# A change to a kernel

A Trainium2 kernel in raw Bass. Each change is traced through the code before it is run; then its result is given, and at the end why.

## The inputs

From the reference program:

~~~python
kernel_name = 'mk_prb_d1_jaxref_r4_1e4857'
~~~

The reference program's inputs, by name, type and shape:

~~~text
L0_attn_x: float32 [16, 512, 256]
L0_attn_Wk: float32 [256, 256]
L0_attn_bk: float32 [256]
L0_attn_Wq: float32 [256, 256]
L0_attn_bq: float32 [256]
L0_attn_Wv: float32 [256, 256]
L0_attn_bv: float32 [256]
L0_ffn_W_r: float32 [256, 256]
L0_ffn_W_k: float32 [256, 256]
L0_ffn_W_v: float32 [256, 256]
L0_ffn_mu_r: float32 [256]
L0_ffn_mu_k: float32 [256]
~~~

## The kernel

This version passes the check below. Lines that stand in the diff are not repeated here, as marked.

~~~python
from concourse import mybir
from contextlib import ExitStack
def attention_and_channel_mix_kernel(nc, x, Wk, bk, Wq, bq, Wv, bv, Wr, Wkf, Wvf, mu_r, mu_k, out):
    F32 = mybir.dt.float32
    F32R = mybir.dt.float32r
    ALU = mybir.AluOpType
    ACT = mybir.ActivationFunctionType
    AX = mybir.AxisListType
    B, S, D = x.shape
    P = 128
    NT = S // P
    NC = D // P
    EPS = 1e-5
# ... lines 14 to 20 stand in the diff
    PROB_TILES = ((3,), (2, 0), (1,))
# ... lines 22 to 35 stand in the diff
            return ctx.enter_context(nc.sbuf_tensor(name, shape, dt))
        def sem(name):
            return ctx.enter_context(nc.semaphore(name))
        x_all = sb("x_all", [P, B, NT, D])
        xn = sb("xn", [P, NT, D])
        xT = sb("xT", [P, NC, S + 2])
        x_hi, x_lo = sb("x_hi", [P, NC, S], F32R), sb("x_lo", [P, NC, S], F32R)
        x_first, t_first = sb("x_first", [P, NC, P]), sb("t_first", [P, NC, P])
        diff = sb("diff", [P, NC, S])
        mixk, mixr = sb("mixk", [P, NC, S]), sb("mixr", [P, NC, S])
# ... lines 46 to 86 stand in the diff
        b_loaded = {n: sem(f"b_loaded_{n}") for n in ("q", "k", "v")}
# ... lines 88 to 94 stand in the diff
        diff_ready = sem("diff_ready")
        mixk_ready, mixk_hi_ready, mixk_lo_ready = sem("mixk_ready"), sem("mixk_hi_ready"), sem("mixk_lo_ready")
        mixr_ready, mixr_hi_ready, mixr_lo_ready = sem("mixr_ready"), sem("mixr_hi_ready"), sem("mixr_lo_ready")
        t_ready, t_hi_ready, t_lo_ready = sem("t_ready"), sem("t_hi_ready"), sem("t_lo_ready")
        v_ready, v_hi_ready, v_lo_ready = sem("v_ready"), sem("v_hi_ready"), sem("v_lo_ready")
        masked = sem("masked")
# ... lines 101 to 117 stand in the diff
        W_SCALE = {"m": 1.0, "v": 1.0, "kf": 1.0, "r": 1.0, "vf": 0.5}
        def by_chunk(n):
            return psum[:, W_BANK[n], :].rearrange("p (c o) -> p c o", o=D)
        block = ctx.enter_context(nc.Block())
        x_v = x.rearrange("b (t p) d -> b p t d", p=P)
        out_v = out.rearrange("b (t p) d -> b p t d", p=P)
        @block.sync
        def _(sp):
            for h in range(2):
                sp.dma_start(x_all[:, 0, 2 * h:2 * h + 2, :], x_v[0, :, 2 * h:2 * h + 2, :]).then_inc(x0_loaded[h], 16)
            def load_w(n, w_in):
                sp.dma_start(raw[n][:, :, :], w_in.rearrange("(o p) c -> p o c", p=P)).then_inc(w_loaded[n], 16)
            load_w("kf", Wkf)
            load_w("v", Wv)
# ... lines 132 to 157 stand in the diff
            def three_passes(dst, parts):
                for n, ((s_hi, s_lo), (m_hi, m_lo)) in enumerate(parts):
                    nc.tensor.matmul(dst, s_hi, m_hi, start=(n == 0), stop=False)
                    nc.tensor.matmul(dst, s_hi, m_lo, start=False, stop=False)
                    last = nc.tensor.matmul(dst, s_lo, m_hi, start=False, stop=(n == len(parts) - 1))
# ... lines 163 to 192 stand in the diff
                    if i % 2 == 1:
                        last.then_inc(v_ready, 1)
            def transpose_w(n):
                for c in range(NC):
                    for o in range(NC):
                        last = nc.tensor.transpose(psum[:, W_BANK[n], c * D + o * P:c * D + (o + 1) * P],
                                                   raw[n][:, o, c * P:(c + 1) * P], ident[:, :])
                last.then_inc(w_ready, 1)
            pe.wait_ge(zeroed, 1)
            for _ in range(WARM_UP):
                nc.tensor.matmul(psum[:, 7, 0:2 * P], probs[:, 0:P], probs[:, 0:2 * P], start=True, stop=True)
            pe.wait_ge(consts_ready, 4)
            pe.wait_ge(w_loaded["kf"], 16)
            transpose_w("kf")
            pe.wait_ge(w_shifted["q"], 2)
            pe.wait_ge(w_shifted["k"], 2)
            for c in range(NC):
                for o in range(NC):
# ... lines 211 to 304 stand in the diff
                sc.dma_start(raw[n][:, :, :], w_in.rearrange("(o p) c -> p o c", p=P)).then_inc(w_loaded[n], 16)
            sc.preload_act_table(ACT.Exp)
            for n in ("q", "k", "v"):
                sc.wait_ge(w_loaded[n], 16)
                for o in range(NC):
                    nc.scalar.activation(scratch[n][:, o, :], raw[n][:, o, :], ACT.Copy,
                                         accum_out=row_total[:, QKV[n], o:o + 1]).then_inc(total_ready, 1)
            def whole_x(c):
                nc.scalar.activation(x_first[:, c, :], psum[:, XT_BANK[c], 0:P], ACT.Copy, bias=UNIT)
# ... lines 314 to 328 stand in the diff
                    sc.wait_ge(t_ready, 2 * b + d + 1)
                    nc.scalar.activation(t_first[:, d, :], psum[:, T_BANK[d], 0:P], ACT.Copy)
                    nc.scalar.activation(t_hi[:, d, :], psum[:, T_BANK[d], :], ACT.Copy).then_inc(t_hi_ready, 1)
# ... lines 332 to 339 stand in the diff
            def whole_w(n):
                nc.scalar.activation(raw[n][:, :, :], by_chunk(n), ACT.Copy, scale=W_SCALE[n]).then_inc(w_whole_ready, 1)
            upper_w("kf")
            whole_w("kf")
            upper_w("m")
            for c in range(NC):
                sc.wait_ge(xT_ready, c + 1)
                upper_x(c)
            for c in range(NC):
                sc.wait_ge(x_lo_ready, c + 1)
                whole_x(c)
            upper_w("v")
            upper_t(0)
            upper_w("r")
            whole_w("r")
            upper_w("vf")
            whole_w("vf")
# ... lines 357 to 423 stand in the diff
                last.then_inc(ready, 1)
            def lower_t(b, chunks=range(NC)):
                for d in chunks:
                    dv.wait_ge(t_hi_ready, 2 * b + d + 1)
                    nc.vector.tensor_tensor(t_lo[:, d, :], psum[:, T_BANK[d], :], f32(t_hi[:, d, :]),
                                            ALU.subtract).then_inc(t_lo_ready, 1)
# ... lines 430 to 437 stand in the diff
                                        ALU.subtract).then_inc(w_lo_ready, 1)
            def prepare(names, at):
                these = slice(QKV[names[0]], QKV[names[-1]] + 1)
                dv.wait_ge(total_ready, NC * (QKV[names[-1]] + 1))
                nc.vector.tensor_scalar(neg_mean_w[:, these, :], row_total[:, these, :], -1.0 / D, None, ALU.mult).then_inc(mean_ready, 1)
                for n in names:
                    dv.wait_ge(b_loaded[n], 16)
                dv.wait_ge(mean_ready, at)
                nc.vector.scalar_tensor_tensor(out=shift[:, these, :], in0=bias[:, these, :], scalar=UNIT,
                                               in1=neg_mean_w[:, these, :], op0=ALU.mult, op1=ALU.add).then_inc(shift_ready, 1)
                dv.wait_ge(shift_ready, at)
                for n in names:
# ... lines 450 to 540 stand in the diff
                gp.dma_start(bias[:, QKV[n], :], b_in.rearrange("(o p) -> p o", p=P),
                             allow_slow_non_contiguous=True).then_inc(b_loaded[n], 16)
            gp.memset(probs[:, 0:2 * P], 0.0).then_inc(zeroed, 1)
            gp.memset(neg_half[:, :], -0.5).then_inc(consts_ready, 1)
            gp.memset(xT[:, :, 0:1], 0.0).then_inc(consts_ready, 1)
            load_bias("q", bq)
            load_bias("k", bk)
            load_bias("v", bv)
            for tile in (ident, mask):
                gp.memset(tile[:, :], 0.0).then_inc(zeroed, 1)
            gp.wait_ge(zeroed, 3)
            gp.affine_select(out=ident[:, :], in_=ident[:, :], compare_op=ALU.not_equal, fill=1.0, base=0,
                             pattern=[[-1, P]], channel_multiplier=1).then_inc(consts_ready, 1)
            causal = mask[:, :].rearrange("p (a k) -> p a k", k=P)
            gp.affine_select(out=causal, in_=causal, compare_op=ALU.is_ge, fill=MASKED, base=0,
# ... lines 556 to 562 stand in the diff
            inverse_deviation(0)
            for n, m_in in (("k", mu_k), ("r", mu_r)):
                gp.dma_start(mu[n][:, :], m_in.rearrange("(c p) -> p c", p=P), allow_slow_non_contiguous=True).then_inc(mu_loaded, 16)
            def lower_w(n):
                gp.wait_ge(w_whole_ready, MIX_W_AT[n])
                nc.gpsimd.tensor_tensor(w_lo[n][:, :, :], raw[n][:, :, :], f32(w_hi[n][:, :, :]),
                                        ALU.subtract).then_inc(mix_w_lo_ready, 1)
            lower_w("kf")
            for c in range(NC):
# ... lines 572 to 609 stand in the diff
    import numpy as _np
    import concourse.bacc as _bacc
    from concourse import mybir as _mybir
    from concourse.bass_utils import run_bass_kernel_spmd as _run
    nc = _bacc.Bacc("TRN2", target_bir_lowering=False, num_devices=1)
    arrays, args = {}, []
    for name in _INS:
        a = _np.ascontiguousarray(inputs[name])
        arrays[f"in_{name}"] = a
        args.append(nc.dram_tensor(f"in_{name}", a.shape, _mybir.dt.from_np(a.dtype), kind="ExternalInput").ap())
    out = nc.dram_tensor("out_0", inputs["L0_attn_x"].shape, _mybir.dt.float32, kind="ExternalOutput").ap()
    attention_and_channel_mix_kernel(nc, *args, out)
    r = _run(nc, [arrays], core_ids=[0])
    return r.results[0]["out_0"]
~~~

## The check

Each version is built for the chip and then run in the instruction-level simulator with its race detector on. The run must end, and the outputs must be finite and agree with the reference within bounds. A version can fail by a data race, a semaphore race, a deadlock, NaN or inf, wrong values, a read of memory that it has not written, or a refusal by the build. The simulator fills memory that was never written with NaN and refuses most reads of bytes that still belong to an earlier tile.

## Change 1, to the kernel above

~~~diff
--- before.py
+++ after.py
@@ -14,7 +14,6 @@
     UNIT = float(D) ** -0.5
     MASKED = -1e30
     WARM_UP = 6
-    LOOP = (1, B - 2)
     PROB_AT = {3: 0, 2: 512, 0: 896, 1: 1024}
     PROB_COLS = 1280
     PROB_GROUPS = ((0, 512), (512, 1024), (1024, 1280))
@@ -22,14 +21,14 @@
     SCORES = {3: (0, 0), 2: (1, 0), 1: (2, 0), 0: (2, 256)}
     SCORE_ORDER = (3, 2, 1, 0)
     XT_BANK = (3, 4)
-    T_BANK = (5, 4)
     KEY_BANK = (5, 6)
     PROB_BANK = (7, 0, 1)
-    GATE_BANK = (2, 3)
-    ATTN_BANK = (4, 5)
-    FFN_BANK = (6, 7)
-    LAST_FFN_BANK = (6, 7, 0, 1)
-    V_BANK = (6, 7)
+    GATE_BANK = (2, 5)
+    T_BANK = (6, 3)
+    V_BANK = (4, 2)
+    FFN_BANK = (5, 7)
+    ATTN_BANK = (3, 6)
+    ATTN_ORDER = (3, 2, 1, 0)
     ctx = ExitStack()
     with ctx:
         def sb(name, shape, dt=F32):
@@ -46,41 +45,41 @@
         mixk_hi, mixk_lo = sb("mixk_hi", [P, NC, S], F32R), sb("mixk_lo", [P, NC, S], F32R)
         mixr_hi, mixr_lo = sb("mixr_hi", [P, NC, S], F32R), sb("mixr_lo", [P, NC, S], F32R)
         t_hi, t_lo = sb("t_hi", [P, NC, S], F32R), sb("t_lo", [P, NC, S], F32R)
-        v_hi, v_lo = sb("v_hi", [P, NT, D], F32R), sb("v_lo", [P, NT, D], F32R)
+        v_hi = [sb(f"v_hi{n}", [P, NT, D], F32R) for n in range(2)]
+        v_lo = [sb(f"v_lo{n}", [P, NT, D], F32R) for n in range(2)]
         probs = sb("probs", [P, PROB_COLS])
         pT_hi, pT_lo = sb("pT_hi", [P, PROB_COLS], F32R), sb("pT_lo", [P, PROB_COLS], F32R)
         relu = sb("relu", [P, NC, S])
         act = sb("act", [P, NC, S])
         act_hi, act_lo = sb("act_hi", [P, NC, S], F32R), sb("act_lo", [P, NC, S], F32R)
         gate = sb("gate", [P, NT, D])
-        attn = sb("attn", [P, NT, D])
-        ffn = sb("ffn", [P, NT, D])
-        y = sb("y", [P, NT, D])
         stats = sb("stats", [P, NT, 6])
         mv = sb("mv", [P, NT, 2])
         var_eps, rstd = sb("var_eps", [P, NT]), sb("rstd", [P, NT])
+        neg_mean, shift_x = sb("neg_mean", [P, NT]), sb("shift_x", [P, NT])
         neg_half = sb("neg_half", [P, NT])
         neg_max, row_sum, inv_sum = sb("neg_max", [P, NT]), sb("row_sum", [P, NT]), sb("inv_sum", [P, NT])
         ident = sb("ident", [P, P])
         mask = sb("mask", [P, 2 * P])
-        raw = {n: sb(f"raw_{n}", [P, NC, D]) for n in ("q", "k", "v")}
-        raw.update({"r": ffn[:, 0:2, :], "vf": ffn[:, 2:4, :], "kf": y[:, 0:2, :]})
+        raw = {n: sb(f"raw_{n}", [P, NC, D]) for n in ("q", "k", "v", "kf", "r", "vf")}
         QKV = {"q": 0, "k": 1, "v": 2}
         bias, shift = sb("bias", [P, 3, NC]), sb("shift", [P, 3, NC])
         row_total, neg_mean_w = sb("row_total", [P, 3, NC]), sb("neg_mean_w", [P, 3, NC])
         mu = {n: sb(f"mu_{n}", [P, NC]) for n in ("r", "k")}
-        scratch = {"q": gate[:, 0:2, :], "k": gate[:, 2:4, :], "v": attn[:, 0:2, :]}
+        scratch = {"q": gate[:, 0:2, :], "k": gate[:, 2:4, :], "v": relu[:, 0, :].rearrange("p (c o) -> p c o", o=D)}
         w_hi = {n: sb(f"w_hi_{n}", [P, NC, D], F32R) for n in ("m", "v", "kf", "r", "vf")}
         w_lo = {n: sb(f"w_lo_{n}", [P, NC, D], F32R) for n in ("m", "v", "kf", "r", "vf")}
         psum = ctx.enter_context(nc.psum_tensor("psum", [P, 8, 512], F32))
         def tile_of(banks, i):
             return psum[:, banks[i // 2], (i % 2) * D:(i % 2 + 1) * D]
+        def by_tile(bank):
+            return psum[:, bank, :].rearrange("p (t d) -> p t d", d=D)
         def score_tile(i, cols):
             bank, at = SCORES[i]
             return psum[:, bank, at:at + cols]
         def f32(ap):
             return ap.bitcast(F32)
-        x_loaded = sem("x_loaded")
+        x_loaded = [sem(f"x_loaded_{b}") for b in range(B)]
         x0_loaded = [sem(f"x0_loaded_{h}") for h in range(2)]
         y_stored = sem("y_stored")
         w_loaded = {n: sem(f"w_loaded_{n}") for n in ("q", "k", "v", "kf", "r", "vf")}
@@ -88,7 +87,7 @@
         mu_loaded = sem("mu_loaded")
         zeroed, consts_ready = sem("zeroed"), sem("consts_ready")
         stats_ready, mv_ready = sem("stats_ready"), sem("mv_ready")
-        var_ready, rstd_ready = sem("var_ready"), sem("rstd_ready")
+        var_ready, rstd_ready, shift_x_ready = sem("var_ready"), sem("rstd_ready"), sem("shift_x_ready")
         xn_ready = sem("xn_ready")
         xT_ready = sem("xT_ready")
         xT_copied, x_hi_ready, x_lo_ready = sem("xT_copied"), sem("x_hi_ready"), sem("x_lo_ready")
@@ -101,17 +100,17 @@
         scores_ready, max_ready, exp_ready = sem("scores_ready"), sem("max_ready"), sem("exp_ready")
         pT_ready, pT_hi_ready, pT_lo_ready = sem("pT_ready"), sem("pT_hi_ready"), sem("pT_lo_ready")
         inv_ready = sem("inv_ready")
-        attn_ready, attn_added = sem("attn_ready"), sem("attn_added")
+        attn_ready = sem("attn_ready")
         key_ready, relu_ready = sem("key_ready"), sem("relu_ready")
         act_ready, act_hi_ready, act_lo_ready = sem("act_ready"), sem("act_hi_ready"), sem("act_lo_ready")
         gate_ready, tanh_ready = sem("gate_ready"), sem("tanh_ready")
-        ffn_ready, ffn_gated = sem("ffn_ready"), sem("ffn_gated")
+        ffn_ready, ffn_gated, ffn_added = sem("ffn_ready"), sem("ffn_gated"), sem("ffn_added")
         y_ready = sem("y_ready")
         total_ready, mean_ready, shift_ready = sem("total_ready"), sem("mean_ready"), sem("shift_ready")
         w_shifted = {n: sem(f"w_shifted_{n}") for n in ("q", "k", "v")}
         w_ready, w_hi_ready, w_lo_ready = sem("w_ready"), sem("w_hi_ready"), sem("w_lo_ready")
         w_whole_ready, mix_w_lo_ready = sem("w_whole_ready"), sem("mix_w_lo_ready")
-        W_BANK = {"kf": 0, "m": 5, "v": 6, "r": 1, "vf": 2}
+        W_BANK = {"kf": 0, "m": 5, "v": 2, "r": 1, "vf": 7}
         W_AT = {n: i + 1 for i, n in enumerate(W_BANK)}
         ATTN_W_AT = {"m": 1, "v": 2}
         MIX_W_AT = {"kf": 1, "r": 2, "vf": 3}
@@ -132,26 +131,19 @@
             load_w("r", Wr)
             load_w("vf", Wvf)
             def load(b):
-                sp.dma_start(x_all[:, b, :, :], x_v[b]).then_inc(x_loaded, 16)
-            def load_ahead(b):
-                sp.wait_ge(x_loaded, 16 * b + 32)
-                load(b + 3)
-            def store(b):
-                sp.wait_ge(y_ready, 2 * b + 2)
-                sp.dma_start(out_v[b], y[:, :, :]).then_inc(y_stored, 16)
+                sp.dma_start(x_all[:, b, :, :], x_v[b]).then_inc(x_loaded[b], 16)
             load(1)
-            sp.wait_ge(x_loaded, 16)
+            sp.wait_ge(x_loaded[1], 16)
             load(2)
-            load_ahead(0)
-            store(0)
-            with sp.Fori(LOOP[0], B - 3) as b:
-                load_ahead(b)
-                store(b)
-            for b in (B - 3, B - 2):
-                store(b)
-            for t in range(NT):
-                sp.wait_ge(y_ready, 2 * (B - 1) + t + 1)
-                sp.dma_start(out_v[B - 1, :, t, :], y[:, t, :]).then_inc(y_stored, 16)
+            sp.wait_ge(x_loaded[2], 16)
+            for b in range(B - 1):
+                if b + 3 < B:
+                    load(b + 3)
+                sp.wait_ge(y_ready, 4 * b + 4)
+                sp.dma_start(out_v[b], x_all[:, b, :, :]).then_inc(y_stored, 16)
+            for n, i in enumerate(ATTN_ORDER):
+                sp.wait_ge(y_ready, 4 * (B - 1) + n + 1)
+                sp.dma_start(out_v[B - 1, :, i, :], x_all[:, B - 1, i, :]).then_inc(y_stored, 16)
             sp.wait_ge(y_stored, 16 * (B - 1 + NT))
         @block.tensor
         def _(pe):
@@ -163,30 +155,31 @@
                 return last
             def halves(hi, lo, c, cols):
                 return hi[:, c, cols], lo[:, c, cols]
-            def transpose_x(b, first=False):
+            def transpose_x(b):
                 pe.wait_ge(xn_ready, 4 * b + 4)
-                if not first:
-                    pe.wait_ge(tanh_ready, 2 * b - 2)
+                if b > 0:
+                    pe.wait_ge(y_ready, 4 * b - 4)
+                    pe.wait_ge(v_lo_ready, 2 * b - 1)
                 for c in range(NC):
                     for i in range(NT):
                         last = nc.tensor.transpose(psum[:, XT_BANK[c], i * P:(i + 1) * P],
                                                    xn[:, i, c * P:(c + 1) * P], ident[:, :])
                     last.then_inc(xT_ready, 1)
-            def project_t(b, first=False):
+            def project_t(b):
                 pe.wait_ge(x_hi_ready, 2 * b + 2)
                 pe.wait_ge(x_lo_ready, 2 * b + 2)
+                if b == 0:
+                    pe.wait_ge(xT_copied, NC)
+                else:
+                    pe.wait_ge(relu_ready, 2 * b)
                 for d in range(NC):
-                    if not first:
-                        pe.wait_ge(attn_added, 4 * b - 2 + 2 * d)
-                    elif d == 1:
-                        pe.wait_ge(xT_copied, NC)
                     three_passes(psum[:, T_BANK[d], :], [
                         (halves(w_hi["m"], w_lo["m"], c, slice(d * P, (d + 1) * P)), halves(x_hi, x_lo, c, slice(0, S)))
                         for c in range(NC)]).then_inc(t_ready, 1)
-            def project_v(b, first=False):
+            def project_v(b):
                 for i in range(NT):
-                    if i % 2 == 0 and not first:
-                        pe.wait_ge(ffn_gated, 2 * b - 1 + i // 2)
+                    if i == 2 and b > 0:
+                        pe.wait_ge(tanh_ready, 2 * b - 1)
                     last = three_passes(tile_of(V_BANK, i), [
                         (halves(x_hi, x_lo, c, slice(i * P, (i + 1) * P)), halves(w_hi["v"], w_lo["v"], c, slice(0, D)))
                         for c in range(NC)])
@@ -211,94 +204,99 @@
                     last = nc.tensor.matmul(psum[:, W_BANK["m"], c * D:(c + 1) * D], raw["k"][:, o, c * P:(c + 1) * P],
                                             raw["q"][:, o, :], start=(o == 0), stop=(o == NC - 1))
             last.then_inc(w_ready, 1)
-            transpose_x(0, first=True)
+            transpose_x(0)
             pe.wait_ge(w_shifted["v"], 2)
             transpose_w("v")
             for n in ("r", "vf"):
                 pe.wait_ge(w_loaded[n], 16)
                 transpose_w(n)
             pe.wait_ge(w_lo_ready, ATTN_W_AT["m"])
-            project_t(0, first=True)
+            project_t(0)
             pe.wait_ge(w_lo_ready, ATTN_W_AT["v"])
-            project_v(0, first=True)
-            def turn(b, following, first=False):
+            project_v(0)
+            def scores(b):
                 pe.wait_ge(t_lo_ready, 2 * b + 2)
                 for i in SCORE_ORDER:
-                    if first and i > 0:
+                    if b == 0 and i > 1:
                         pe.wait_ge(w_whole_ready, 4 - i)
                     if i == 1:
-                        pe.wait_ge(tanh_ready, 2 * b)
+                        pe.wait_ge(v_lo_ready, 2 * b + 2)
                     if i > 0:
-                        last = three_passes(score_tile(i, (i + 1) * P), [
+                        three_passes(score_tile(i, (i + 1) * P), [
                             (halves(x_hi, x_lo, c, slice(i * P, (i + 1) * P)), halves(t_hi, t_lo, c, slice(0, (i + 1) * P)))
-                            for c in range(NC)])
+                            for c in range(NC)]).then_inc(scores_ready, 1)
                     else:
                         for c in range(NC):
                             last = nc.tensor.matmul(score_tile(0, P), x_first[:, c, :], t_first[:, c, :],
                                                     start=(c == 0), stop=(c == NC - 1))
-                    if i != 1:
                         last.then_inc(scores_ready, 1)
-                if following:
-                    transpose_x(b + 1)
-                if first:
+            def keys(b):
+                if b == 0:
                     pe.wait_ge(mix_w_lo_ready, MIX_W_AT["kf"])
+                else:
+                    pe.wait_ge(ffn_gated, 2 * b)
+                    pe.wait_ge(y_ready, 4 * b)
                 pe.wait_ge(mixk_lo_ready, b + 1)
-                pe.wait_ge(v_lo_ready, 2 * b + 1)
                 for o in range(NC):
                     three_passes(psum[:, KEY_BANK[o], :], [
                         (halves(w_hi["kf"], w_lo["kf"], c, slice(o * P, (o + 1) * P)), halves(mixk_hi, mixk_lo, c, slice(0, S)))
                         for c in range(NC)]).then_inc(key_ready, 1)
-                pe.wait_ge(v_lo_ready, 2 * b + 2)
+            def transpose_probs(b):
+                if b == 0:
+                    pe.wait_ge(w_whole_ready, MIX_W_AT["vf"])
+                pe.wait_ge(exp_ready, 4 * b + 4)
                 for g, tiles in enumerate(PROB_TILES):
-                    if g == 0:
-                        pe.wait_ge(exp_ready, 4 * b + 1)
-                    if g == 1:
-                        pe.wait_ge(exp_ready, 4 * b + 4)
                     for i in tiles:
                         for j in range(i + 1):
                             at = PROB_AT[i] + j * P
                             last = nc.tensor.transpose(psum[:, PROB_BANK[g], at % 512:at % 512 + P],
                                                        probs[:, at:at + P], ident[:, :])
                     last.then_inc(pT_ready, 1)
-                if first:
+            def gates(b):
+                if b == 0:
                     pe.wait_ge(mix_w_lo_ready, MIX_W_AT["r"])
                 pe.wait_ge(mixr_lo_ready, b + 1)
                 for i in range(NT):
-                    if following and i == 2:
-                        pe.wait_ge(x_hi_ready, 2 * b + 3)
+                    if i == 2:
+                        pe.wait_ge(relu_ready, 2 * b + 1)
                     last = three_passes(tile_of(GATE_BANK, i), [
                         (halves(mixr_hi, mixr_lo, c, slice(i * P, (i + 1) * P)), halves(w_hi["r"], w_lo["r"], c, slice(0, D)))
                         for c in range(NC)])
                     if i % 2 == 1:
                         last.then_inc(gate_ready, 1)
-                if following:
-                    pe.wait_ge(x_hi_ready, 2 * b + 4)
-                pe.wait_ge(relu_ready, 2 * b + 2)
-                for n, i in enumerate((3, 2, 0, 1)):
-                    if i > 0:
-                        pe.wait_ge(pT_lo_ready, 3 * b + (3, 2, 1)[i - 1])
-                    last = three_passes(tile_of(ATTN_BANK, i), [
-                        ((pT_hi[:, PROB_AT[i] + j * P:PROB_AT[i] + (j + 1) * P], pT_lo[:, PROB_AT[i] + j * P:PROB_AT[i] + (j + 1) * P]),
-                         (v_hi[:, j, :], v_lo[:, j, :])) for j in range(i + 1)])
-                    if n % 2 == 1:
-                        last.then_inc(attn_ready, 1)
-                if first:
+            def channel_mix(b):
+                if b == 0:
                     pe.wait_ge(mix_w_lo_ready, MIX_W_AT["vf"])
                 pe.wait_ge(act_lo_ready, 2 * b + 2)
+                pe.wait_ge(tanh_ready, 2 * b + 2)
                 for i in range(NT):
-                    last = three_passes(tile_of(FFN_BANK, i) if following else psum[:, LAST_FFN_BANK[i], 0:D], [
+                    if i == 2:
+                        pe.wait_ge(pT_lo_ready, 3 * b + 1)
+                    last = three_passes(tile_of(FFN_BANK, i), [
                         (halves(act_hi, act_lo, c, slice(i * P, (i + 1) * P)), halves(w_hi["vf"], w_lo["vf"], c, slice(0, D)))
                         for c in range(NC)])
-                    if i % 2 == 1 or not following:
+                    if i % 2 == 1:
                         last.then_inc(ffn_ready, 1)
+            def attention(b):
+                pe.wait_ge(pT_lo_ready, 3 * b + 3)
+                pe.wait_ge(t_lo_ready, min(2 * b + 4, 2 * B))
+                for i in ATTN_ORDER:
+                    three_passes(tile_of(ATTN_BANK, i), [
+                        ((pT_hi[:, PROB_AT[i] + j * P:PROB_AT[i] + (j + 1) * P], pT_lo[:, PROB_AT[i] + j * P:PROB_AT[i] + (j + 1) * P]),
+                         (v_hi[b % 2][:, j, :], v_lo[b % 2][:, j, :])) for j in range(i + 1)]).then_inc(attn_ready, 1)
+            for b in range(B):
+                following = b + 1 < B
+                scores(b)
+                if following:
+                    transpose_x(b + 1)
+                keys(b)
+                transpose_probs(b)
+                gates(b)
                 if following:
                     project_t(b + 1)
                     project_v(b + 1)
-            turn(0, True, first=True)
-            with pe.Fori(*LOOP) as b:
-                turn(b, True)
-            turn(B - 2, True)
-            turn(B - 1, False)
+                channel_mix(b)
+                attention(b)
         @block.scalar
         def _(sc):
             for n, w_in in (("q", Wq), ("k", Wk)):
@@ -314,15 +312,21 @@
                 nc.scalar.activation(xT[:, c, 1:S + 1], psum[:, XT_BANK[c], :], ACT.Copy).then_inc(xT_copied, 1)
             def upper_x(c):
                 nc.scalar.activation(x_hi[:, c, :], psum[:, XT_BANK[c], :], ACT.Copy, bias=UNIT).then_inc(x_hi_ready, 1)
-            def copy_x(b):
+            def copy_x(b, c):
+                sc.wait_ge(xT_ready, 2 * b + c + 1)
                 sc.wait_ge(mixr_ready, b)
-                for c in range(NC):
-                    sc.wait_ge(xT_ready, 2 * b + c + 1)
-                    whole_x(c)
-                    upper_x(c)
-            def upper_mix(b, src, dst, src_ready, dst_ready, read):
+                whole_x(c)
+                upper_x(c)
+            def normalise(b):
+                sc.wait_ge(shift_x_ready, b + 1)
+                sc.wait_ge(xT_ready, 2 * b)
+                for t in range(NT):
+                    nc.scalar.activation(xn[:, t, :], x_all[:, b, t, :], ACT.Identity, bias=shift_x[:, t:t + 1],
+                                         scale=rstd[:, t:t + 1]).then_inc(xn_ready, 1)
+            def upper_mix(b, src, dst, src_ready, dst_ready, taken):
                 sc.wait_ge(src_ready, b + 1)
-                sc.wait_ge(read, 2 * b)
+                if b > 0:
+                    sc.wait_ge(taken, 2 * b)
                 nc.scalar.activation(dst[:, :, :], src[:, :, :], ACT.Copy).then_inc(dst_ready, 1)
             def upper_t(b):
                 for d in range(NC):
@@ -332,8 +336,7 @@
             def upper_v(b):
                 for h in range(2):
                     sc.wait_ge(v_ready, 2 * b + h + 1)
-                    nc.scalar.activation(v_hi[:, 2 * h:2 * h + 2, :], psum[:, V_BANK[h], :].rearrange("p (t d) -> p t d", d=D),
-                                         ACT.Copy).then_inc(v_hi_ready, 1)
+                    nc.scalar.activation(v_hi[b % 2][:, 2 * h:2 * h + 2, :], by_tile(V_BANK[h]), ACT.Copy).then_inc(v_hi_ready, 1)
             def upper_w(n):
                 sc.wait_ge(w_ready, W_AT[n])
                 nc.scalar.activation(w_hi[n][:, :, :], by_chunk(n), ACT.Copy, scale=W_SCALE[n]).then_inc(w_hi_ready, 1)
@@ -357,67 +360,70 @@
             upper_v(0)
             upper_mix(0, mixk, mixk_hi, mixk_ready, mixk_hi_ready, key_ready)
             upper_mix(0, mixr, mixr_hi, mixr_ready, mixr_hi_ready, gate_ready)
-            def turn(b, following):
+            normalise(1)
+            def exps(b):
                 for n, i in enumerate(SCORE_ORDER):
-                    sc.wait_ge(max_ready, 3 * b + min(n, 2) + 1)
+                    sc.wait_ge(max_ready, 4 * b + n + 1)
                     nc.scalar.activation(probs[:, PROB_AT[i]:PROB_AT[i] + (i + 1) * P], score_tile(i, (i + 1) * P), ACT.Exp,
                                          bias=neg_max[:, i:i + 1], accum_out=row_sum[:, i:i + 1]).then_inc(exp_ready, 1)
-                if following:
-                    copy_x(b + 1)
-                sc.wait_ge(act_ready, 2 * b)
+            def rectify(b, o):
+                sc.wait_ge(key_ready, 2 * b + o + 1)
+                if b > 0:
+                    sc.wait_ge(act_ready, 2 * b - 1 + o)
+                nc.scalar.activation(relu[:, o, :], psum[:, KEY_BANK[o], :], ACT.Relu).then_inc(relu_ready, 1)
+            for b in range(B):
+                following = b + 1 < B
+                exps(b)
                 for o in range(NC):
-                    sc.wait_ge(key_ready, 2 * b + o + 1)
-                    nc.scalar.activation(relu[:, o, :], psum[:, KEY_BANK[o], :], ACT.Relu).then_inc(relu_ready, 1)
+                    rectify(b, o)
+                    if following:
+                        copy_x(b + 1, o)
                 for g, (lo, hi) in enumerate(PROB_GROUPS):
                     sc.wait_ge(pT_ready, 3 * b + g + 1)
                     nc.scalar.activation(pT_hi[:, lo:hi], psum[:, PROB_BANK[g], 0:hi - lo], ACT.Copy).then_inc(pT_hi_ready, 1)
                 for o in range(NC):
-                    sc.wait_ge(act_ready, 2 * b + o + 1)
-                    nc.scalar.activation(act_hi[:, o, :], act[:, o, :], ACT.Copy).then_inc(act_hi_ready, 1)
-                sc.wait_ge(ffn_gated, 2 * b)
+                    sc.wait_ge(relu_ready, 2 * b + o + 1)
+                    nc.scalar.activation(act_hi[:, o, :], relu[:, o, :], ACT.Square).then_inc(act_hi_ready, 1)
+                if b > 0:
+                    sc.wait_ge(ffn_added, 2 * b)
                 for h in range(2):
                     sc.wait_ge(gate_ready, 2 * b + h + 1)
-                    nc.scalar.activation(gate[:, 2 * h:2 * h + 2, :], psum[:, GATE_BANK[h], :].rearrange("p (t d) -> p t d", d=D),
-                                         ACT.Tanh, scale=0.5).then_inc(tanh_ready, 1)
+                    nc.scalar.activation(gate[:, 2 * h:2 * h + 2, :], by_tile(GATE_BANK[h]), ACT.Tanh, scale=0.5).then_inc(tanh_ready, 1)
                 if following:
+                    upper_t(b + 1)
+                    upper_v(b + 1)
                     upper_mix(b + 1, mixk, mixk_hi, mixk_ready, mixk_hi_ready, key_ready)
                     upper_mix(b + 1, mixr, mixr_hi, mixr_ready, mixr_hi_ready, gate_ready)
-                    upper_t(b + 1)
-                    upper_v(b + 1)
-            turn(0, True)
-            with sc.Fori(*LOOP) as b:
-                turn(b, True)
-            turn(B - 2, True)
-            turn(B - 1, False)
+                if b + 2 < B:
+                    normalise(b + 2)
         @block.vector
         def _(dv):
-            def statistics(b, loaded):
+            def statistics(b):
                 for t in range(NT):
-                    loaded(t)
+                    if b == 0:
+                        dv.wait_ge(x0_loaded[t // 2], 16)
+                    elif t == 0:
+                        dv.wait_ge(x_loaded[b], 16)
                     nc.vector.bn_stats(stats[:, t, :], x_all[:, b, t, :]).then_inc(stats_ready, 1)
-            def aggregate(b):
+                dv.wait_ge(stats_ready, 4 * b + 4)
+                if b > 1:
+                    dv.wait_ge(shift_x_ready, b - 1)
                 for t in range(NT):
                     nc.vector.bn_aggr(mv[:, t, :], stats[:, t, :]).then_inc(mv_ready, 1)
                 dv.wait_ge(mv_ready, 4 * b + 4)
+                nc.vector.tensor_scalar(neg_mean[:, :], mv[:, :, 0], -1.0, None, ALU.mult)
                 nc.vector.tensor_scalar(var_eps[:, :], mv[:, :, 1], EPS, None, ALU.add).then_inc(var_ready, 1)
-            def normalise(b, tiles=range(NT)):
-                if 0 in tiles:
-                    dv.wait_ge(rstd_ready, b + 1)
-                    dv.wait_ge(xT_ready, 2 * b)
-                for t in tiles:
-                    nc.vector.tensor_scalar(xn[:, t, :], x_all[:, b, t, :], mv[:, t, 0:1], rstd[:, t:t + 1],
-                                            ALU.subtract, ALU.mult).then_inc(xn_ready, 1)
             def difference(b):
                 dv.wait_ge(xT_copied, 2 * b + 2)
                 nc.vector.tensor_tensor(diff[:, :, :], xT[:, :, 1:S + 1], xT[:, :, 0:S], ALU.subtract).then_inc(diff_ready, 1)
-            def lower_x(b, whole):
-                for c in range(NC):
-                    dv.wait_ge(x_hi_ready, 2 * b + c + 1)
-                    nc.vector.scalar_tensor_tensor(out=x_lo[:, c, :], in0=whole(c), scalar=UNIT, in1=f32(x_hi[:, c, :]),
-                                                   op0=ALU.add, op1=ALU.subtract).then_inc(x_lo_ready, 1)
+            def lower_x(b, c, whole):
+                dv.wait_ge(x_hi_ready, 2 * b + c + 1)
+                nc.vector.scalar_tensor_tensor(out=x_lo[:, c, :], in0=whole, scalar=UNIT, in1=f32(x_hi[:, c, :]),
+                                               op0=ALU.add, op1=ALU.subtract).then_inc(x_lo_ready, 1)
             def mix(b, m, dst, ready, lo_ready):
                 dv.wait_ge(diff_ready, b + 1)
-                dv.wait_ge(lo_ready, b)
+                if b > 0:
+                    dv.wait_ge(lo_ready, b)
                 for c in range(NC):
                     last = nc.vector.scalar_tensor_tensor(out=dst[:, c, :], in0=diff[:, c, :], scalar=mu[m][:, c:c + 1],
                                                           in1=xT[:, c, 0:S], op0=ALU.mult, op1=ALU.add)
@@ -430,8 +436,8 @@
             def lower_v(b):
                 for h in range(2):
                     dv.wait_ge(v_hi_ready, 2 * b + h + 1)
-                    nc.vector.tensor_tensor(v_lo[:, 2 * h:2 * h + 2, :], psum[:, V_BANK[h], :].rearrange("p (t d) -> p t d", d=D),
-                                            f32(v_hi[:, 2 * h:2 * h + 2, :]), ALU.subtract).then_inc(v_lo_ready, 1)
+                    nc.vector.tensor_tensor(v_lo[b % 2][:, 2 * h:2 * h + 2, :], by_tile(V_BANK[h]),
+                                            f32(v_hi[b % 2][:, 2 * h:2 * h + 2, :]), ALU.subtract).then_inc(v_lo_ready, 1)
             def lower_w(n):
                 dv.wait_ge(w_hi_ready, W_AT[n])
                 nc.vector.tensor_tensor(w_lo[n][:, :, :], by_chunk(n), f32(w_hi[n][:, :, :]),
@@ -450,91 +456,68 @@
                     for o in range(NC):
                         nc.vector.tensor_scalar(raw[n][:, o, :], raw[n][:, o, :], shift[:, QKV[n], o:o + 1],
                                                 UNIT if n == "q" else 1.0, ALU.add, ALU.mult).then_inc(w_shifted[n], 1)
-            statistics(0, lambda t: dv.wait_ge(x0_loaded[t // 2], 16))
-            dv.wait_ge(stats_ready, 4)
-            aggregate(0)
+            statistics(0)
             prepare(("q", "k"), 1)
-            normalise(0)
+            dv.wait_ge(rstd_ready, 1)
+            for t in range(NT):
+                nc.vector.tensor_scalar(xn[:, t, :], x_all[:, 0, t, :], mv[:, t, 0:1], rstd[:, t:t + 1],
+                                        ALU.subtract, ALU.mult).then_inc(xn_ready, 1)
             dv.wait_ge(consts_ready, 4)
             prepare(("v",), 2)
             lower_w("m")
-            lower_x(0, lambda c: psum[:, XT_BANK[c], :])
-            statistics(1, lambda t: dv.wait_ge(x_loaded, 16))
+            for c in range(NC):
+                lower_x(0, c, psum[:, XT_BANK[c], :])
+            statistics(1)
             lower_w("v")
-            dv.wait_ge(stats_ready, 8)
-            aggregate(1)
             lower_t(0, (0,))
             dv.wait_ge(mu_loaded, 32)
             mix(0, "k", mixk, mixk_ready, mixk_lo_ready)
             lower_t(0, (1,))
             mix(0, "r", mixr, mixr_ready, mixr_lo_ready)
-            normalise(1)
             lower_v(0)
-            def turn(b, following, after_next):
+            def maxima(b):
                 for n, i in enumerate(SCORE_ORDER):
-                    if i > 0:
-                        dv.wait_ge(scores_ready, 3 * b + n + 1)
-                        bank, at = SCORES[i]
-                        diagonal = psum[:, bank, at + i * P:at + (i + (1 if i > 1 else 2)) * P]
-                        nc.vector.tensor_tensor(diagonal, diagonal, mask[:, 0:P if i > 1 else 2 * P], ALU.add).then_inc(masked, 1)
-                        dv.wait_ge(masked, 3 * b + n + 1)
-                    last = nc.vector.tensor_reduce(neg_max[:, i:i + 1], score_tile(i, (i + 1) * P), AX.X, ALU.max,
-                                                   negate=True)
-                    if i != 1:
-                        last.then_inc(max_ready, 1)
-                if after_next:
-                    statistics(b + 2, lambda t: dv.wait_ge(x_loaded, 16 * b + 32) if t == 0 else None)
-                    dv.wait_ge(stats_ready, 4 * b + 12)
+                    dv.wait_ge(scores_ready, 4 * b + n + 1)
+                    bank, at = SCORES[i]
+                    diagonal = psum[:, bank, at + i * P:at + (i + 1) * P]
+                    nc.vector.tensor_tensor(diagonal, diagonal, mask[:, 0:P], ALU.add).then_inc(masked, 1)
+                    dv.wait_ge(masked, 4 * b + n + 1)
+                    nc.vector.tensor_reduce(neg_max[:, i:i + 1], score_tile(i, (i + 1) * P), AX.X, ALU.max,
+                                            negate=True).then_inc(max_ready, 1)
+            def weigh(b):
+                dv.wait_ge(ffn_added, 2 * b + 2)
+                for n, i in enumerate(ATTN_ORDER):
+                    dv.wait_ge(attn_ready, 4 * b + n + 1)
+                    nc.vector.scalar_tensor_tensor(out=x_all[:, b, i, :], in0=tile_of(ATTN_BANK, i), scalar=inv_sum[:, i:i + 1],
+                                                   in1=x_all[:, b, i, :], op0=ALU.mult, op1=ALU.add).then_inc(y_ready, 1)
+            for b in range(B):
+                following = b + 1 < B
+                maxima(b)
+                if b + 2 < B:
+                    statistics(b + 2)
                 dv.wait_ge(exp_ready, 4 * b + 4)
                 nc.vector.reciprocal(inv_sum[:, :], row_sum[:, :]).then_inc(inv_ready, 1)
-                if after_next:
-                    aggregate(b + 2)
                 if following:
+                    for c in range(NC):
+                        lower_x(b + 1, c, xT[:, c, 1:S + 1])
                     difference(b + 1)
-                if after_next:
-                    normalise(b + 2, (0, 1))
                 for g, (lo, hi) in enumerate(PROB_GROUPS):
                     dv.wait_ge(pT_hi_ready, 3 * b + g + 1)
                     nc.vector.tensor_tensor(pT_lo[:, lo:hi], psum[:, PROB_BANK[g], 0:hi - lo], f32(pT_hi[:, lo:hi]),
                                             ALU.subtract).then_inc(pT_lo_ready, 1)
-                if after_next:
-                    normalise(b + 2, (2, 3))
                 if following:
-                    lower_x(b + 1, lambda c: xT[:, c, 1:S + 1])
                     mix(b + 1, "k", mixk, mixk_ready, mixk_lo_ready)
                     mix(b + 1, "r", mixr, mixr_ready, mixr_lo_ready)
-                dv.wait_ge(inv_ready, b + 1)
-                dv.wait_ge(y_ready, 2 * b)
-                for n, i in enumerate((3, 2, 0, 1)):
-                    dv.wait_ge(attn_ready, 2 * b + n // 2 + 1)
-                    nc.vector.scalar_tensor_tensor(out=attn[:, i, :], in0=tile_of(ATTN_BANK, i), scalar=inv_sum[:, i:i + 1],
-                                                   in1=x_all[:, b, i, :], op0=ALU.mult, op1=ALU.add).then_inc(attn_added, 1)
-                dv.wait_ge(tanh_ready, 2 * b + 2)
-                if following:
-                    for h in range(2):
-                        two = slice(2 * h, 2 * h + 2)
-                        dv.wait_ge(ffn_ready, 2 * b + h + 1)
-                        nc.vector.scalar_tensor_tensor(out=ffn[:, two, :], in0=gate[:, two, :], scalar=1.0,
-                                                       in1=psum[:, FFN_BANK[h], :].rearrange("p (t d) -> p t d", d=D),
-                                                       op0=ALU.add, op1=ALU.mult).then_inc(ffn_gated, 1)
-                else:
-                    dv.wait_ge(attn_added, 4 * b + 4)
-                    dv.wait_ge(y_stored, 16 * b)
-                    for i in range(NT):
-                        dv.wait_ge(ffn_ready, 2 * b + i + 1)
-                        nc.vector.scalar_tensor_tensor(out=ffn[:, i, :], in0=gate[:, i, :], scalar=1.0,
-                                                       in1=psum[:, LAST_FFN_BANK[i], 0:D],
-                                                       op0=ALU.add, op1=ALU.mult).then_inc(ffn_gated, 1)
-                        dv.wait_ge(ffn_gated, 2 * b + i + 1)
-                        nc.vector.tensor_tensor(y[:, i, :], attn[:, i, :], ffn[:, i, :], ALU.add).then_inc(y_ready, 1)
-                if following:
                     lower_t(b + 1)
                     lower_v(b + 1)
-            turn(0, True, True)
-            with dv.Fori(*LOOP) as b:
-                turn(b, True, True)
-            turn(B - 2, True, False)
-            turn(B - 1, False, False)
+                for h in range(2):
+                    two = slice(2 * h, 2 * h + 2)
+                    dv.wait_ge(tanh_ready, 2 * b + h + 1)
+                    dv.wait_ge(ffn_ready, 2 * b + h + 1)
+                    nc.vector.scalar_tensor_tensor(out=gate[:, two, :], in0=gate[:, two, :], scalar=1.0, in1=by_tile(FFN_BANK[h]),
+                                                   op0=ALU.add, op1=ALU.mult).then_inc(ffn_gated, 1)
+                dv.wait_ge(inv_ready, b + 1)
+                weigh(b)
         @block.gpsimd
         def _(gp):
             def load_bias(n, b_in):
@@ -556,7 +539,11 @@
                              pattern=[[0, 2], [-1, P]], channel_multiplier=1).then_inc(consts_ready, 1)
             def inverse_deviation(b):
                 gp.wait_ge(var_ready, b + 1)
+                if b > 1:
+                    gp.wait_ge(xn_ready, 4 * b)
                 nc.gpsimd.tensor_tensor(rstd[:, :], var_eps[:, :], neg_half[:, :], ALU.pow).then_inc(rstd_ready, 1)
+                gp.wait_ge(rstd_ready, b + 1)
+                nc.gpsimd.tensor_tensor(shift_x[:, :], neg_mean[:, :], rstd[:, :], ALU.mult).then_inc(shift_x_ready, 1)
             def lower(b, whole, hi, lo, hi_ready, lo_ready):
                 gp.wait_ge(hi_ready, b + 1)
                 nc.gpsimd.tensor_tensor(lo[:, :, :], whole[:, :, :], f32(hi[:, :, :]), ALU.subtract).then_inc(lo_ready, 1)
@@ -572,38 +559,32 @@
                 gp.wait_ge(xT_copied, c + 1)
                 last = nc.gpsimd.tensor_tensor(diff[:, c, :], xT[:, c, 1:S + 1], xT[:, c, 0:S], ALU.subtract)
             last.then_inc(diff_ready, 1)
+            gp.wait_ge(xn_ready, 4)
             inverse_deviation(1)
             lower_w("r")
             lower(0, mixk, mixk_hi, mixk_lo, mixk_hi_ready, mixk_lo_ready)
             lower_w("vf")
             lower(0, mixr, mixr_hi, mixr_lo, mixr_hi_ready, mixr_lo_ready)
-            def turn(b, following, after_next):
-                if after_next:
+            for b in range(B):
+                if b + 2 < B:
                     inverse_deviation(b + 2)
                 for o in range(NC):
                     gp.wait_ge(relu_ready, 2 * b + o + 1)
-                    if o == 0:
-                        gp.wait_ge(act_hi_ready, 2 * b)
-                        gp.wait_ge(act_lo_ready, 2 * b)
+                    if b > 0:
+                        gp.wait_ge(act_lo_ready, 2 * b - 1 + o)
                     nc.gpsimd.tensor_tensor(act[:, o, :], relu[:, o, :], relu[:, o, :], ALU.mult).then_inc(act_ready, 1)
                 for o in range(NC):
+                    gp.wait_ge(act_ready, 2 * b + o + 1)
                     gp.wait_ge(act_hi_ready, 2 * b + o + 1)
                     nc.gpsimd.tensor_tensor(act_lo[:, o, :], act[:, o, :], f32(act_hi[:, o, :]),
                                             ALU.subtract).then_inc(act_lo_ready, 1)
-                if following:
+                if b + 1 < B:
                     lower(b + 1, mixk, mixk_hi, mixk_lo, mixk_hi_ready, mixk_lo_ready)
                     lower(b + 1, mixr, mixr_hi, mixr_lo, mixr_hi_ready, mixr_lo_ready)
-                    gp.wait_ge(attn_added, 4 * b + 4)
-                    gp.wait_ge(y_stored, 16 * b)
-                    for h in range(2):
-                        two = slice(2 * h, 2 * h + 2)
-                        gp.wait_ge(ffn_gated, 2 * b + h + 1)
-                        nc.gpsimd.tensor_tensor(y[:, two, :], attn[:, two, :], ffn[:, two, :], ALU.add).then_inc(y_ready, 1)
-            turn(0, True, True)
-            with gp.Fori(*LOOP) as b:
-                turn(b, True, True)
-            turn(B - 2, True, False)
-            turn(B - 1, False, False)
+                for h in range(2):
+                    two = slice(2 * h, 2 * h + 2)
+                    gp.wait_ge(ffn_gated, 2 * b + h + 1)
+                    nc.gpsimd.tensor_tensor(x_all[:, b, two, :], x_all[:, b, two, :], gate[:, two, :], ALU.add).then_inc(ffn_added, 1)
 _INS = ["L0_attn_x", "L0_attn_Wk", "L0_attn_bk", "L0_attn_Wq", "L0_attn_bq", "L0_attn_Wv", "L0_attn_bv",
         "L0_ffn_W_r", "L0_ffn_W_k", "L0_ffn_W_v", "L0_ffn_mu_r", "L0_ffn_mu_k"]
 def kernel(**inputs):
~~~

### Trace

1. Hunks in order.
- Constants: `LOOP` goes, and the banks become T (6,3), V (4,2), GATE (2,5), FFN (5,7), ATTN (3,6). `ATTN_ORDER` is (3,2,1,0). XT (3,4), KEY (5,6) and PROB (7,0,1) stay.
- Buffers: `v_hi`/`v_lo` are doubled; `attn`, `ffn` and `y` go; `neg_mean` and `shift_x` are new; `raw` kf/r/vf get their own space; scratch v moves into `relu`.
- Semaphores: `x_loaded` per batch, `shift_x_ready` and `ffn_added` new, `attn_added` gone. `W_BANK` puts v in 2 and vf in 7.
- Sync: loads run ahead and stores come from `x_all`.
- Tensor: one increment per score tile and per attention tile, with a new order of stages.
- Scalar: `normalise` with scale and bias, `rectify`, Square for `act_hi`.
- Vector: `statistics` absorbs `aggregate`; `maxima`, gating in place, `weigh`.
- GpSimd: `shift_x`, and `x_all` += `gate`.

2. Space. Three 4 KiB buffers go (12 KiB). Added are 8 KiB for the second v pair, 6 KiB for `raw`, and a few bytes of statistics. Growth is about 2 KiB.

3. Startup banks. `transpose_w("v")` writes bank 2, and `project_v(0)` writes it at i=2 after `w_lo_ready` 2. `project_t(0)` uses bank 6 (free) and bank 3, after `x_hi_ready` 2, `x_lo_ready` 2 and `pe.wait_ge(xT_copied, NC)`. V bank 4 is covered by the same waits. Bank 7 holds vf until `w_whole_ready` 3, which `transpose_probs(0)` waits for. These are ordered.

4. Steady banks, trip b=1. `transpose_x(2)` writes banks 3 and 4. It waits `y_ready` 4 (attention of batch 0 left bank 3) and `v_lo_ready` 3 (V half 0 of batch 1 left bank 4). `keys(1)` writes banks 5 and 6 after `ffn_gated` 2 and `y_ready` 4. `gates(1)` writes bank 2 after `exp_ready` 8, and bank 5 after `relu_ready` 3. `project_t(2)` waits `relu_ready` 4 for bank 6. `project_v(2)` waits `tanh_ready` 3 for bank 2. `channel_mix(1)` waits `tanh_ready` 4 and, for bank 7, `pT_lo_ready` 4. Between stages the banks are handed over properly.

5. Does the new order deadlock? For b=0, ACT does exps, then rectify and copy_x, where `xT_ready` 3 needs `transpose_x(1)`. That waits `xn_ready` 8 from `normalise(1)` before the loop, `y_ready` 0 and `v_lo_ready` 1. ACT then does pT_hi, Square, tanh, upper_t(1), upper_v(1) and upper_mix(1). PE reaches `project_v(1)` before `channel_mix(0)`, which needs `act_lo_ready` 2 from GpSimd and `tanh_ready` 2. Vector finishes lower_t(1) and lower_v(1), then gates on `ffn_ready` 1 and 2. GpSimd's lower(1) needs `mixk_hi_ready` 2, which ACT gives before `normalise(2)`, and then adds for `ffn_added` 2. `weigh(0)` waits for that and for `attn_ready`; `attention(0)` waits `t_lo_ready` 4, already raised. The last batch waits `min(2 * b + 4, 2 * B)` = 2B, which is reachable. No cycle is found.

6. `relu`, `act` and `gate`. `rectify(1,0)` waits `act_ready` 1 and `rectify(1,1)` waits 2, so GpSimd has read that chunk. The next Relu waits for `key_ready`, and `keys(b+1)` follows `channel_mix(b)` on PE, which waits for `act_lo_ready` 2b+2, raised by GpSimd after Square's `act_hi_ready`. Square(1) overwrites `act_hi` after `pT_ready` 4, which follows `channel_mix(0)` on PE. `gate` is rewritten only after `ffn_added` 2b. These close.

7. `neg_mean` is a new buffer. Who orders its reuse? Vector writes it in `statistics(b)` for every b: `nc.vector.tensor_scalar(neg_mean[:, :], mv[:, :, 0], -1.0, ...)`. GpSimd reads it in `nc.gpsimd.tensor_tensor(shift_x[:, :], neg_mean[:, :], rstd[:, :], ALU.mult)`, after `gp.wait_ge(rstd_ready, b + 1)`. The guard on Vector is `if b > 1: dv.wait_ge(shift_x_ready, b - 1)`.
- b=1: no guard. Between the two writes Vector waits `rstd_ready` 1, which GpSimd raises before the `shift_x` read for batch 0. The other waits before `statistics(1)` are `consts_ready` 4, biases, `mean_ready`, `shift_ready`, `w_hi_ready` 2, `x_hi_ready` 1 and 2, and `x_loaded[1]`. The constants and biases on GpSimd come before `inverse_deviation(0)`, and the rest come from ACT, PE, DMA or Vector. None follows the `shift_x` read.
- So Vector's second write of `neg_mean` and GpSimd's first read are unordered.

8. b=2: the guard is `shift_x_ready` 1, i.e. batch 0 only. GpSimd's `inverse_deviation(1)` reads `var_eps` and `neg_mean` of batch 1. `statistics(2)` follows `maxima(0)`, fed by `scores(0)`, which waits `t_lo_ready` 2, `w_whole_ready` 1 and 2, and `v_lo_ready` 2. `v_lo(0)` follows mix(0) on Vector, hence GpSimd's `diff_ready`, but `diff` is computed before `inverse_deviation(1)`. This pair is unordered too. From b=3 on, `act_lo_ready` through `channel_mix` orders it, since `inverse_deviation(b-1)` comes earlier on the GpSimd queue.

9. Scores share a bank. `SCORES` has 1: (2, 0) and 0: (2, 256), both in bank 2, partitions 0-127. Formerly `if i != 1:` withheld the increment until tile 0 was also done, and `max_ready` likewise. Now tile 1 raises `scores_ready` to 3, and PE goes straight on to `nc.tensor.matmul(score_tile(0, P), ...)` in bank 2, columns 256-383. Vector, on `scores_ready` 3, reads and writes columns 128-255 of the same bank. Do disjoint columns help? The Trainium skill's PSUM page says that two engines in one bank and quadrant at once collide whatever the columns, with error 1004 and wrong data. No wait stands between these accesses.

10. The next pair: after `max_ready` 3, ACT's Exp reads tile 1 of bank 2 while Vector, on `scores_ready` 4, masks and reduces tile 0 there. This is the same conflict between ACT and Vector.

11. Attention: tiles 3 and 2 both lie in bank 6 (`ATTN_BANK[1]`), and 1 and 0 in bank 3. Each tile now raises `attn_ready`. `weigh(0)` reads tile 3 at `attn_ready` 1 while PE writes tile 2 in bank 6. `ffn_added` may delay Vector, but nothing orders it after the second tile. A third conflict.

12. Remaining: `x_all[b]` is added to by GpSimd after `ffn_gated`, then by Vector after `ffn_added` 2b+2, then stored on `y_ready` 4b+4, or in the last batch tile by tile on `y_ready` 4(B-1)+n+1. Each `x_loaded[b]` from b=1 on counts one DMA. ATTN reads `v_hi[b % 2]`, and `upper_v(b+1)` writes the other slot. These close.

13. Ranking. The `neg_mean` reuse is met first, in the prologue, and is unordered by the semaphores although its timing may be benign. The bank 2 overlap between score matmuls and masking comes next and is near certain in time; attention repeats it. Both kinds are unordered accesses, so a data race or bank conflict is expected, with no deadlock or build refusal found.

Verdict before the run: it fails with a data race (chance of passing: 7 in 100).

### Result

The version failed with a data race.

~~~text
RaceCondition: Single-core race (core 0)
WRITE(neg_mean) without proper synchronization with prior op READ(neg_mean) which is Pool instruction #17, but this WRITE is only synchronized with Pool instructions through #16.
Prior Instruction I-5354 :  PL TensorTensor wait:S[rstd_ready]>=1 out=[dt.float32@shift_x_set:[[4, 128], [1, 4]]] in=[dt.float32@neg_mean_set:[[4, 128], [1, 4]], dt.float32@rstd_set:[[4, 128], [1, 4]]] op=AluOpType.mult  update:S[shift_x_ready]++1
Current Instruction I-4149 : DVE TensorScalarPtr wait:S[mv_ready]>=8 out=[dt.float32@neg_mean_set:[[4, 128], [1, 4]]] in=[dt.float32@mv_set:[[8, 128], [2, 4]], -1] op0=AluOpType.mult reverse0=False op1=AluOpType.bypass reverse1=False apply_transpose=False is_tensor_scalar_addr=False is_scalar_tensor_tensor=False is_tensor_tensor_scan=False negate_second_output=False 
~~~

## Trying a fix

Steps 7 and 8 found this. I-4149 is batch 1's `neg_mean` write; I-5354, Pool #17, is batch 0's read, one past the covered #16. The guard must count the preceding batch. Steps 9 to 11's shared banks need later waits too.

~~~diff
--- before.py
+++ after.py
@@ -364,5 +364,5 @@
             def exps(b):
                 for n, i in enumerate(SCORE_ORDER):
-                    sc.wait_ge(max_ready, 4 * b + n + 1)
+                    sc.wait_ge(max_ready, 4 * b + (4 if i < 2 else n + 1))
                     nc.scalar.activation(probs[:, PROB_AT[i]:PROB_AT[i] + (i + 1) * P], score_tile(i, (i + 1) * P), ACT.Exp,
                                          bias=neg_max[:, i:i + 1], accum_out=row_sum[:, i:i + 1]).then_inc(exp_ready, 1)
@@ -407,6 +407,6 @@
                     nc.vector.bn_stats(stats[:, t, :], x_all[:, b, t, :]).then_inc(stats_ready, 1)
                 dv.wait_ge(stats_ready, 4 * b + 4)
-                if b > 1:
-                    dv.wait_ge(shift_x_ready, b - 1)
+                if b > 0:
+                    dv.wait_ge(shift_x_ready, b)
                 for t in range(NT):
                     nc.vector.bn_aggr(mv[:, t, :], stats[:, t, :]).then_inc(mv_ready, 1)
@@ -478,5 +478,5 @@
             def maxima(b):
                 for n, i in enumerate(SCORE_ORDER):
-                    dv.wait_ge(scores_ready, 4 * b + n + 1)
+                    dv.wait_ge(scores_ready, 4 * b + (4 if i < 2 else n + 1))
                     bank, at = SCORES[i]
                     diagonal = psum[:, bank, at + i * P:at + (i + 1) * P]
@@ -488,5 +488,5 @@
                 dv.wait_ge(ffn_added, 2 * b + 2)
                 for n, i in enumerate(ATTN_ORDER):
-                    dv.wait_ge(attn_ready, 4 * b + n + 1)
+                    dv.wait_ge(attn_ready, 4 * b + 2 * (n // 2) + 2)
                     nc.vector.scalar_tensor_tensor(out=x_all[:, b, i, :], in0=tile_of(ATTN_BANK, i), scalar=inv_sum[:, i:i + 1],
                                                    in1=x_all[:, b, i, :], op0=ALU.mult, op1=ALU.add).then_inc(y_ready, 1)
~~~

`shift_x_ready` b follows GpSimd's last reads of `neg_mean` and `var_eps` for batch b-1, and needs nothing from `statistics(b)`, so no cycle arises. Tiles 1 and 0 are touched only after both matmuls, exponentiated after both reductions, and attention is read by bank pair. Each awaited count is raised by one engine without depending on the waiter. The remaining risk is a hidden race elsewhere in the large reordering. Chance of passing: 83 in 100.

The patched version passed the check.

The pass confirms that the `neg_mean` order is complete and brings no deadlock; the bank waits were not tested alone, and the patched version was not run on a chip. It cures the fault, giving up the per-tile overlap of Vector and ACT with bank 2 and of Vector with the attention matmuls. "without depending on the waiter" is false: `shift_x_ready` b follows `var_ready` b, which Vector itself raises in the preceding `statistics`.

## Why change 1 failed

A reader on another engine must be waited for before its operand is rewritten; the rule comes from the message and the code. Before the change there was no `neg_mean`: Vector normalised from `mv` on its own queue. `var_eps`, which Vector writes and GpSimd reads, was ordered by the `rstd_ready` wait in `normalise`, before the next `aggregate`. The shared banks were protected by `if i != 1:` for scores and by one `attn_ready` increment per pair.

On a chip the reported pair spoils nothing used: batch 0 is normalised from `mv` and `rstd`, and its `shift_x` is never read. The same guard at b=2 leaves batch 1's live `neg_mean` open, with timing not run. Independently, the failing version's bank 2 and bank 6 overlaps can raise `PSUM_COLLISION` and give wrong data, by the Trainium skill's PSUM page.

The trace in hindsight. Step 7 decided it, and step 13 placed it first. Steps 7 and 8 hold. Recounted: the guard is absent at b=1 and equals 1 at b=2; space grows by 14 - 12 = 2 KiB; tile 1's increment brings `scores_ready` to 3.

Step 7's list of Vector's waits leaves out `total_ready`, which ACT raises, and Vector's own `stats_ready` and `mv_ready`; none of them follows the `shift_x` read, so its conclusion stands. It did not notice that batch 0's `shift_x` is never read.

The first run settles only the b=1 pair. Step 8's b=2 pair and the conflicts of steps 9 to 11 were never shown by a message: the first run stopped earlier, and the patched version orders them all. It keeps one increment per tile and makes the readers of a shared bank wait for the second tile's count. "near certain in time" in step 13 was a guess.

To carry over. When a change adds a single-buffered value that one engine writes and another reads each batch, compute the reuse guard's value for the first rewrites and check that it counts the previous batch's read, or that another wait before the rewrite follows that read. A wait for an earlier instruction of the reading engine, such as the one that raises `rstd_ready`, is not enough. When increments are split per tile, check whether two tiles share a PSUM bank.
